# A change to a kernel

A Trainium2 kernel in Tile for eight cores. Each change is traced through the code before it is run; then its result is given, and at the end why.

## The inputs

From the reference program:

~~~python
kernel_name = 'mk_flamingo_gated_d1_seqx_r4_4439c9'
~~~

The reference program's inputs, by name, type and shape, before any split over the cores:

~~~text
x: bfloat16 [4, 512, 512]
ctx_2048: bfloat16 [4, 512, 512]
g_xattn: bfloat16 [1]
g_ffn: bfloat16 [1]
L0_ffn_Wa: bfloat16 [512, 1536]
L0_ffn_Wp: bfloat16 [512, 512]
L0_ffn_w_std: bfloat16 [16]
L0_ffn_w_rec: bfloat16 [16]
~~~

## The kernel

This version passes the check below.

~~~python
import contextlib
import functools
import numpy as np
import ml_dtypes
import concourse.bass as bass
from concourse import mybir
from concourse.libnrt import PhysicalAddress, get_dma_mask_from_physical, logical_to_physical_core_id
ALU = mybir.AluOpType
ACT = mybir.ActivationFunctionType
AX = mybir.AxisListType
BF = mybir.dt.bfloat16
F16 = mybir.dt.float16
F32 = mybir.dt.float32
I32 = mybir.dt.int32
I16 = mybir.dt.int16
POOL = mybir.EngineType.Pool
SP = mybir.EngineType.SP
SUM_LO, SUM_HI = 1e-28, 1e28
RND = float(1.5 * 2**30)
def input_shard_spec():
    return {
        "x": (("core_a", "core_b"), None, None),
        "ctx_2048": (("core_a", "core_b"), "hbm", None),
    }
def _const_table():
    t = np.zeros((128, 512), np.float32)
    p = np.arange(128)
    t[:, 0:128] = np.eye(128)
    t[:, 128:256] = p[:, None] <= p[None, :]
    for h in range(16):
        mine = p // 32 == h % 4
        t[h, 256:384] = mine & (p % 32 < 24)
        t[h, 384:512] = mine & (p % 32 >= 24)
    return t.astype(ml_dtypes.bfloat16)
def _half_table():
    t = np.zeros((2, 16, 10), np.float32)
    for m in range(2):
        for i in range(8):
            t[m, 8 * m + i, i // 4] = 1.0
            t[m, 8 * m + i, 2 + i] = 1.0
    return t.reshape(32, 10).astype(ml_dtypes.bfloat16)
@functools.cache
def _phys(logical, node):
    return logical_to_physical_core_id(logical, node, trn_type="TRN2")
@functools.cache
def _mask(a, b):
    return get_dma_mask_from_physical(a, b)
def _route(arm, r):
    lg = arm.logical
    dst = _phys(lg - lg % 8 + r, arm.node_id_4)
    pa = PhysicalAddress.from_phys(dst)
    m = _mask(arm.pa.phys, dst)
    return dict(pid=pa.pnc, routing_id=pa.rid, dma_engine_mask=m), bin(m).count("1")
def kernel(tc, ins, outs):
    nc = tc.nc
    v, s, g, pe = nc.vector, nc.scalar, nc.gpsimd, nc.tensor
    out = outs[0]
    ctab = nc.inline_tensor(_const_table(), name="ctab")
    htab = nc.inline_tensor(_half_table(), name="htab")
    s.preload_act_table_set("natural_log_exp_and_others")
    h = nc.sync.snap(nc.sync.partition_id() % 2)
    with tc.sbuf_pool(name="sb", bufs=1) as sb, tc.psum_pool(name="ps", bufs=1) as ps:
        def psA(dt=F32, shape=(128, 512)):
            return ps.tile(list(shape), dt, tag="A", bufs=6, name="A")
        def psO(dt, shape):
            return ps.tile(list(shape), dt, tag="O", bufs=2, name="O")
        def T(shape, dt, name):
            return sb.tile(list(shape), dt, name=name)
        wqr = T([128, 2, 4, 256], BF, "wqr")
        xnr = [T([128, 2, 4, 128], BF, f"xnr{a}") for a in range(2)]
        xr = T([128, 2, 2, 256], BF, "xr")
        yr = [T([128, 2, 2, 256], BF, "yrA"), T([128, 2, 2, 128], BF, "yrC"), T([128, 2, 2, 128], BF, "yrD")]
        ev01 = [T([128, 8, 256], BF, f"ev{t}") for t in range(2)]
        ev = [[T([128, 2, 256], BF, f"ev{t}{b}") for b in range(4)] for t in (2, 3)]
        flags = T([1, 8, 32], F32, "flags")
        cb = T([128, 512], BF, "cb")
        hs = T([16, 10], BF, "hs")
        xt = T([128, 2, 512], BF, "xt")
        ct = T([128, 2, 512], BF, "ct")
        wqk = T([128, 4, 2, 192], BF, "wqk")
        wlo = T([128, 4, 2, 64], BF, "wlo")
        wv = T([128, 4, 256], BF, "wv")
        wp = T([128, 4, 256], BF, "wp")
        gg = T([128, 2], BF, "gg")
        wsr = T([16, 2], BF, "wsr")
        c_in = ins["ctx_2048"][0].rearrange("(j p) d -> j p d", p=128)
        x_in = ins["x"][0].rearrange("(a two p) d -> two a p d", two=2, p=128)
        wa_in = ins["L0_ffn_Wa"].rearrange("(k p) c -> p k c", p=128)
        for j in range(2):
            s.dma_start(out=ct[:, j], in_=c_in[j])
        s.dma_start(out=cb[:], in_=ctab[:])
        for a in range(2):
            nc.sync.dma_start(out=xt[:, a], in_=x_in[bass.ds(h, 1), a][0])
        nc.sync.dma_start(out=gg[:, 0:1], in_=ins["g_xattn"][:].unsqueeze(0).to_broadcast([128, 1]))
        nc.sync.dma_start(out=gg[:, 1:2], in_=ins["g_ffn"][:].unsqueeze(0).to_broadcast([128, 1]))
        nc.sync.dma_start(out=wsr[:, 0:1], in_=ins["L0_ffn_w_std"][:].unsqueeze(1))
        nc.sync.dma_start(out=wsr[:, 1:2], in_=ins["L0_ffn_w_rec"][:].unsqueeze(1))
        nc.sync.dma_start(out=hs[:], in_=htab.rearrange("(h p) c -> h p c", h=2)[bass.ds(h, 1)][0])
        for i in range(2):
            nc.sync.dma_start(out=wlo[:, :, i], in_=wa_in[:, :, 1280 + 128 * i:1408 + 128 * i][:, :, bass.ds(h * 64, 64)])
        for i in range(2):
            nc.sync.dma_start(out=wqk[:, :, i], in_=wa_in[:, :, 384 * i:384 * i + 384][:, :, bass.ds(h * 192, 192)])
        nc.sync.dma_start(out=wv[:], in_=wa_in[:, :, 768:1280][:, :, bass.ds(h * 256, 256)])
        ident = cb[:, 0:128]
        cst = T([128, 4], F32, "cst")
        v.memset(cst[:, 1:2], 1e-5)
        VA = T([128, 4, 8, 33], BF, "VA")
        g.memset(VA[:, :, :, 32:33], 1.0)
        tg = T([128, 2], F32, "tg")
        tg1 = T([128, 1], F32, "tg1")
        with tc.collective(
            replica_groups=[list(range(8))], sems=18,
            shared_outs=[wqr[:], flags[:], xr[:], *[t[:] for t in (*xnr, *yr, *ev01, *ev[0], *ev[1])]],
        ) as cc:
            def send(parts, engines=(POOL,)):
                for arm in tc.SwitchCoreId(list(engines)):
                    k = arm.logical % 8
                    total = {}
                    for sem, dst, src, r, acq in parts(k & 1, k):
                        kw, inc = _route(arm, r)
                        cc.remote_dma(dst, src, remote_sem=cc.sems[sem], **kw)
                        total.setdefault(sem, [0, acq])[0] += inc
                    for sem, (inc, acq) in total.items():
                        cc.wait_inc(cc.sems[sem], inc, acquire=[acq])
            ms = contextlib.ExitStack()
            ms.enter_context(tc.manual_schedule(engines={mybir.EngineType.DVE, mybir.EngineType.Activation, mybir.EngineType.PE, POOL}))
            am = T([128, 8], BF, "am")
            am1 = T([8, 1], F32, "am1")
            amB = T([8, 128], BF, "amB")
            wq, wdq = (T([128, 4, 2], F32, n) for n in ("wq", "wdq"))
            wh = T([128, 4, 2, 128], F16, "wh")
            wo = T([128, 4, 2, 128], BF, "wo")
            st = T([128, 4, 6], F32, "st")
            mv = T([128, 2, 2], F32, "mv")
            nm = T([128, 2], F32, "nm")
            rs = T([128, 2], F32, "rs")
            xm = T([128, 2, 512], F32, "xm")
            ax, xs, xq, xdq = (T([128, 2, 4], F32, n) for n in ("ax", "xs", "xq", "xdq"))
            xh = T([128, 2, 512], F16, "xh")
            xb = T([128, 2, 512], BF, "xb")
            u16 = T([16, 1], F32, "u16")
            uB = T([16, 128], BF, "uB")
            u8 = T([128, 8], F32, "u8")
            wc = T([16, 2], F32, "wc")
            r16 = T([16, 2, 2], BF, "r16")
            qs = T([128, 2], F32, "qs")
            wh8 = T([128, 4, 2, 8, 32], BF, "wh8")
            df = T([128, 4, 8, 8], F32, "df")
            b4 = lambda ap: ap.rearrange("p (b c) -> p b c", b=4)
            f4 = lambda ap: ap.rearrange("p k j c -> p (k j) c")
            bc = lambda ap: ap.rearrange("p k j -> p (k j)").unsqueeze(2).to_broadcast([128, 4, 128])
            hd = lambda ap: ap.rearrange("p k (h d) -> p k h d", h=8)
            def busy(n):
                scr = psO(F32, (128, 512))
                for _ in range(n):
                    pe.matmul(scr[:], lhsT=ident, rhs=cb[:], start=True, stop=True)
            idle = [0]
            def warm(tile):
                n, flat = idle[0], tile[:]
                idle[0] = 0
                if len(flat.shape) > 2:
                    flat = flat.rearrange("p a b -> p (a b)") if len(flat.shape) == 3 else flat.rearrange("p a b c -> p (a b c)")
                w = flat.shape[1]
                while n >= 64:
                    c = min(w, n, 512)
                    if tile.dtype == BF:
                        c = 128
                        pe.transpose(flat[:, 0:128], cb[:, 128:256], ident)
                    else:
                        pe.matmul(flat[:, 0:c], lhsT=ident, rhs=cb[:, 0:c], start=True, stop=True)
                    n -= c
            def rnd(ap):
                w = ap.bitcast(I16)
                v.tensor_scalar(out=w, in0=w, scalar1=RND, scalar2=RND, op0=ALU.add, op1=ALU.subtract)
            def deq_x(eng, a):
                eng.tensor_tensor(out=b4(xb[:, a]), in0=b4(xh[:, a]), in1=xdq[:, a].unsqueeze(2).to_broadcast([128, 4, 128]), op=ALU.mult)
            def center(a):
                s.activation(out=xm[:, a], in_=xt[:, a], func=ACT.Identity, bias=nm[:, a:a + 1])
            def amax_x(a):
                v.tensor_reduce(out=ax[:, a], in_=b4(xm[:, a]), axis=AX.X, op=ALU.max, apply_absolute_value=True)
            g.tensor_scalar(out=u16[:], in0=wsr[:, 1:2], scalar1=0.1, scalar2=None, op0=ALU.is_gt)
            g.tensor_scalar(out=wc[:], in0=wsr[:], scalar1=1e-8, scalar2=None, op0=ALU.max)
            g.tensor_copy(out=uB[:], in_=u16[:].to_broadcast([16, 128]))
            for i in range(2):
                g.tensor_scalar(out=r16[:, i], in0=hs[:, 0:2], scalar1=wc[:, i:i + 1], scalar2=None, op0=ALU.mult)
            xqT = T([128, 2, 4, 128], BF, "xqT")
            x1 = T([128, 2, 512], BF, "x1")
            xn = T([128, 2, 512], BF, "xn")
            xno = T([128, 2, 4, 128], BF, "xno")
            st2 = T([128, 3, 6], F32, "st2")
            mv2 = T([128, 2, 2], F32, "mv2")
            rs2 = T([128, 2], F32, "rs2")
            nb = T([128, 1], F32, "nb")
            bank = {}
            def ctx_amax(j):
                v.tensor_reduce(out=am[:, 4 * j:4 * j + 4], in_=b4(ct[:, j]), axis=AX.X, op=ALU.max, apply_absolute_value=True)
            def turn_ctx(j):
                if j == 0:
                    bank["w"] = [psA(BF, (128, 2, 2, 128)) for _ in range(2)]
                for kb in range(4):
                    pe.transpose(bank["w"][kb // 2][:, kb % 2, j], ct[:, j, kb * 128:kb * 128 + 128], ident)
            def turn_amax():
                bank["am"] = amT = psA(BF, (8, 128))
                pe.transpose(amT[:], am[:], ident)
            def block_amax():
                v.tensor_reduce(out=am1[:], in_=bank["am"][:], axis=AX.X, op=ALU.max)
            def spread_amax():
                v.tensor_copy(out=amB[:], in_=am1[:].to_broadcast([8, 128]))
            def share_amax():
                bank["amP"] = amP = psA(F32, (128, 8))
                pe.matmul(amP[:], lhsT=amB[:], rhs=cb[0:8, 0:8], start=True, stop=True)
                busy(8)
            def ctx_dequant_scale():
                v.tensor_scalar(out=wdq[:].rearrange("p k j -> p j k"), in0=bank["amP"][:].rearrange("p (j k) -> p j k", j=2),
                                scalar1=1e-6, scalar2=256.0 / 448.0, op0=ALU.max, op1=ALU.mult)
            def ctx_quant_scale():
                v.reciprocal(out=wq[:], in_=wdq[:])
            def ctx_scale():
                v.tensor_tensor(out=f4(wh[:, 0:2]), in0=f4(bank["w"][0][:]), in1=bc(wq[:, 0:2]), op=ALU.mult)
            def ctx_scale_act(kb):
                for j in range(2):
                    s.activation(out=wh[:, kb, j], in_=bank["w"][1][:, kb - 2, j], func=ACT.Copy, scale=wq[:, kb, j:j + 1])
            def ctx_dequant(eng, kb):
                if eng == "POOL":
                    g.tensor_tensor(out=wo[:, kb], in0=wh[:, kb], in1=wdq[:, kb].unsqueeze(2).to_broadcast([128, 2, 128]), op=ALU.mult)
                else:
                    for j in range(2):
                        scaled(eng, wo[:, kb, j], wh[:, kb, j], wdq[:, kb, j:j + 1])
            def exchange_ctx():
                flat = wo[:].rearrange("p k j c -> p (k j c)")
                send(lambda m, k: [(0, wqr[:, m].rearrange("p k c -> p (k c)"), flat, r, wqr[:]) for r in (k ^ 1, k)])
            def load_wp():
                s.activation(out=wp[:, 0, 0:1], in_=wo[:, 3, 0, 0:1], func=ACT.Copy)
                nc.sync.dma_start(out=wp[:], in_=ins["L0_ffn_Wp"].rearrange("(k p) c -> p k c", p=128)[:, :, bass.ds(h * 256, 256)])
            def tanh_exp():
                s.activation(out=tg[:], in_=gg[:], func=ACT.Exp, scale=2.0)
            def tanh_add():
                v.tensor_scalar(out=tg[:], in0=tg[:], scalar1=1.0, scalar2=None, op0=ALU.add)
            def tanh_inv():
                v.reciprocal(out=tg[:], in_=tg[:])
            def tanh_end():
                v.tensor_scalar(out=tg[:], in0=tg[:], scalar1=-2.0, scalar2=1.0, op0=ALU.mult, op1=ALU.add)
            def tanh_scaled():
                v.tensor_scalar(out=tg1[:], in0=tg[:, 0:1], scalar1=256.0 / 448.0, scalar2=None, op0=ALU.mult)
            def swap_bits():
                bank["pu"] = pu = psO(F32, (128, 8))
                pe.matmul(pu[:], lhsT=uB[:], rhs=hs[:, 2:10], start=True, stop=True)
            def col_scales():
                bank["psc"] = psc = psO(F32, (128, 2))
                for i in range(2):
                    pe.matmul(psc[:], lhsT=cb[0:16, 256 + 128 * i:384 + 128 * i], rhs=r16[:, i], start=i == 0, stop=i == 1)
            def swap_bits_out():
                s.activation(out=u8[:], in_=bank["pu"][:], func=ACT.Copy)
            def col_scales_out():
                s.activation(out=qs[:], in_=bank["psc"][:], func=ACT.Copy, scale=float(1 / np.sqrt(32.0)))
            def head_weights():
                ql, kl = hd(wlo[:, :, 0]), hd(wlo[:, :, 1])
                ub = u8[:].unsqueeze(1).unsqueeze(3).to_broadcast([128, 4, 8, 8])
                g.tensor_tensor(out=df[:], in0=kl, in1=ql, op=ALU.subtract)
                g.tensor_copy(out=wh8[:, :, 0, :, 0:24], in_=hd(wqk[:, :, 0]))
                g.tensor_copy(out=wh8[:, :, 1, :, 0:24], in_=hd(wqk[:, :, 1]))
                g.tensor_tensor(out=df[:], in0=df[:], in1=ub, op=ALU.mult)
                for i in (1, 0):
                    g.tensor_tensor(out=wh8[:, :, i, :, 24:32], in0=(ql, kl)[i], in1=df[:], op=(ALU.add, ALU.subtract)[i])
            def stats(a):
                v.bn_stats(out=st[:, a], in_=xt[:, a])
            def moments(a):
                v.bn_aggr(out=mv[:, a], in_=st[:, a])
            def minus_mean(a):
                v.tensor_scalar(out=nm[:, a:a + 1], in0=mv[:, a, 0:1], scalar1=-1.0, scalar2=None, op0=ALU.mult)
            def rstd_ln(a):
                s.activation(out=rs[:, a:a + 1], in_=mv[:, a, 1:2], func=ACT.Ln, bias=cst[:, 1:2])
            def rstd_exp(a):
                s.activation(out=rs[:, a:a + 1], in_=rs[:, a:a + 1], func=ACT.Exp, scale=-0.5)
            def act_scale(a):
                v.tensor_scalar(out=xs[:, a], in0=ax[:, a], scalar1=rs[:, a:a + 1], scalar2=1e-4, op0=ALU.mult, op1=ALU.max)
            def act_inv(a):
                v.reciprocal(out=xq[:, a], in_=xs[:, a])
            def act_quant_scale(a):
                v.tensor_scalar(out=xq[:, a], in0=xq[:, a], scalar1=rs[:, a:a + 1], scalar2=448.0 / 256.0, op0=ALU.mult, op1=ALU.mult)
            def act_dequant_scale(a):
                v.tensor_scalar(out=xdq[:, a], in0=xs[:, a], scalar1=tg1[:], scalar2=None, op0=ALU.mult)
            def act_quant(a):
                v.tensor_tensor(out=b4(xh[:, a]), in0=b4(xm[:, a]), in1=xq[:, a].unsqueeze(2).to_broadcast([128, 4, 128]), op=ALU.mult)
            def turn_x(a, e):
                bank["x", a, e] = transposes(xb[:, a], e)
            def turn_x_out(eng, a, e):
                dst, src = xqT[:, a, 2 * e:2 * e + 2], bank["x", a, e][:]
                s.activation(out=dst, in_=src, func=ACT.Copy) if eng == "ACT" else v.tensor_copy(out=dst, in_=src)
            p1s = {}
            def start_x1(a):
                p1s[a] = [psA(F32, (128, 256)) for _ in range(2)] if a == 0 else [psA()]
                w = 512 // len(p1s[a])
                for b, p in enumerate(p1s[a]):
                    pe.matmul(p[:], lhsT=ident, rhs=xt[:, a, w * b:w * b + w], start=True, stop=False)
            def xattn(a, b):
                for kb in range(4):
                    pe.matmul(p1s[a][b][:], lhsT=xqT[:, a, kb], rhs=wqr[:, b, kb] if a == 0 else wqr[:, :, kb], start=False, stop=kb == 3)
            def stats2(a, b):
                v.bn_stats(out=st2[:, 2 * a + b], in_=p1s[a][b][:])
            def moments2(a):
                v.bn_aggr(out=mv2[:, a], in_=st2[:, 0:2] if a == 0 else st2[:, 2])
            def rstd2_ln(a):
                s.activation(out=rs2[:, a:a + 1], in_=mv2[:, a, 1:2], func=ACT.Ln, bias=cst[:, 1:2])
            def rstd2_exp(a):
                s.activation(out=rs2[:, a:a + 1], in_=rs2[:, a:a + 1], func=ACT.Exp, scale=-0.5)
            def shift2():
                v.tensor_scalar(out=nb[:], in0=mv2[:, 0, 0:1], scalar1=rs2[:, 0:1], scalar2=-1.0, op0=ALU.mult, op1=ALU.mult)
            def norm2(a, b):
                w = 512 // len(p1s[a])
                dst, src = xn[:, a, w * b:w * b + w], p1s[a][b][:]
                if b == 0:
                    v.tensor_scalar(out=dst, in0=src, scalar1=mv2[:, a, 0:1], scalar2=rs2[:, a:a + 1], op0=ALU.subtract, op1=ALU.mult)
                else:
                    s.activation(out=dst, in_=src, func=ACT.Identity, scale=rs2[:, a:a + 1], bias=nb[:])
            def x1_out(a, b):
                w = 512 // len(p1s[a])
                s.activation(out=x1[:, a, w * b:w * b + w], in_=p1s[a][b][:], func=ACT.Copy)
            def transposes(src, e):
                pt = psA(BF, (128, 2, 128))
                warm(pt)
                for kb in range(2):
                    pe.transpose(pt[:, kb], src[:, (2 * e + kb) * 128:(2 * e + kb) * 128 + 128], ident)
                return pt
            def turn2(a, e):
                bank["n", a, e] = transposes(xn[:, a], e)
            def turn2_out(eng, a, e):
                dst, src = xno[:, a, 2 * e:2 * e + 2], bank["n", a, e][:]
                s.activation(out=dst, in_=src, func=ACT.Copy) if eng == "ACT" else v.tensor_copy(out=dst, in_=src)
            def exchange_xn(a):
                fl = lambda ap: ap.rearrange("p k c -> p (k c)")
                send(lambda m, k: [(1 + a, fl(xnr[a][:, m]), fl(xno[:, a]), r, xnr[a][:]) for r in (k ^ 1, k)])
            KT = T([128, 2, 2, 256], BF, "KT")
            QT = T([128, 2, 2, 256], BF, "QT")
            def proj_qk(a, i, gi):
                bank["qk", a, i, gi] = pk = psA(F32, (128, 256))
                warm(pk)
                for kt in range(4):
                    pe.matmul(pk[:], lhsT=wh8[:, kt, i, 4 * gi:4 * gi + 4].rearrange("p h d -> p (h d)"),
                              rhs=xnr[a][:, :, kt], start=kt == 0, stop=kt == 3)
            def evac_qk(eng, a, i, gi):
                pk = bank.pop(("qk", a, i, gi))
                if i == 1:
                    dst = KT[:, a, gi]
                    s.activation(out=dst, in_=pk[:], func=ACT.Copy) if eng == "ACT" else v.tensor_copy(out=dst, in_=pk[:])
                else:
                    scaled(eng, QT[:, a, gi], pk[:], qs[:, gi:gi + 1])
            def scaled(eng, dst, src, by):
                if eng == "ACT":
                    s.activation(out=dst, in_=src, func=ACT.Copy, scale=by)
                else:
                    v.tensor_scalar(out=dst, in0=src, scalar1=by, scalar2=None, op0=ALU.mult)
            def proj_v(a, j):
                bank["v", a, j] = pv = psA(F32, (128, 256))
                warm(pv)
                for kt in range(4):
                    pe.matmul(pv[:], lhsT=xnr[a][:, j, kt], rhs=wv[:, kt], start=kt == 0, stop=kt == 3)
            def evac_v(eng, a, j):
                pv = bank.pop(("v", a, j))
                scaled(eng, VA[:, 2 * a + j, :, 0:32], pv[:].rearrange("p (h d) -> p h d", h=8), tg[:, 1:2])
            CH = [(0, 1), (2,), (3,)]
            NT = [2, 1, 1]
            yb = [T([128, 2, NT[c], 128], BF, f"yb{c}") for c in range(3)]
            yo = [T([128, NT[c], 2, 128], BF, f"yo{c}") for c in range(3)]
            RL = T([128, 32], F32, "RL")
            rl = [RL[:, a:b].rearrange("p (g t h) -> p g t h", g=2, h=4) for a, b in ((0, 16), (16, 24), (24, 32))]
            def blocks(c):
                col, runs, at = 0, [], {}
                for j in range(CH[c][-1] + 1):
                    t0 = max(j, CH[c][0])
                    runs.append((j, t0, col))
                    for t in range(t0, CH[c][-1] + 1):
                        at[j, t] = col
                        col += 128
                return runs, at, col
            steps = [(c, q) for c in range(3) for q in range(4)]
            probs = {}
            def scores(k):
                c, q = steps[k]
                runs, at, w = blocks(c)
                bank["s", k] = two = [psA(), psA()]
                warm(two[0])
                for j, t0, col in runs:
                    n_t = CH[c][-1] + 1 - t0
                    for e in range(2):
                        gi, hh = (2 * q + e) // 4, (2 * q + e) % 4
                        rows = slice(32 * hh, 32 * hh + 32)
                        pe.matmul(two[e][:, col:col + 128 * n_t], lhsT=KT[rows, j // 2, gi, 128 * (j % 2):128 * (j % 2) + 128],
                                  rhs=QT[rows, t0 // 2, gi, 128 * (t0 % 2):128 * (t0 % 2) + 128 * n_t],
                                  start=True, stop=True, tile_position=(32 * hh, 0))
            def expo(k, e):
                w = blocks(steps[k][0])[2]
                probs[k, e] = P = sb.tile([128, 512], BF, tag="P", bufs=24, name="P")
                s.activation(out=P[:, 0:w], in_=bank["s", k][e][:, 0:w], func=ACT.Exp)
            def mask(k, e):
                c, P = steps[k][0], probs[k, e]
                w = blocks(c)[2]
                dg = P[:, 0:w].rearrange("p (b c) -> p b c", c=128)
                dg = dg[:, 0:3:2] if c == 0 else dg[:, w // 128 - 1:w // 128]
                v.tensor_tensor(out=dg, in0=dg, in1=cb[:, 128:256].unsqueeze(1).to_broadcast([128, NT[c], 128]), op=ALU.mult)
            def pv(k, e):
                c, q = steps[k]
                n, P = 2 * q + e, probs.pop((k, e))
                gi, hh = n // 4, n % 4
                at = blocks(c)[1]
                if ("o", c, gi) not in bank:
                    bank["o", c, gi] = psO(F32, (128, NT[c], 4, 33))
                    warm(bank["o", c, gi])
                O = bank["o", c, gi]
                for i, t in enumerate(CH[c]):
                    for j in range(t + 1):
                        pe.matmul(O[:, i, hh], lhsT=P[:, at[j, t]:at[j, t] + 128], rhs=VA[:, j, n], start=j == 0, stop=j == t)
            def inverse(c, gi):
                v.reciprocal(out=rl[c][:, gi], in_=bank["o", c, gi][:, :, :, 32])
            def normalize(c, gi):
                v.tensor_tensor(out=yb[c][:, gi].rearrange("p t (h d) -> p t h d", h=4), in0=bank["o", c, gi][:, :, :, 0:32],
                                in1=rl[c][:, gi].unsqueeze(3).to_broadcast([128, NT[c], 4, 32]), op=ALU.mult)
            def turn_y(c, gi):
                bank["y", c, gi] = py = psO(BF, (128, NT[c], 128))
                warm(py)
                for i in range(NT[c]):
                    pe.transpose(py[:, i], yb[c][:, gi, i], ident)
            def y_out(eng, c, gi):
                src = bank["y", c, gi][:]
                s.activation(out=yo[c][:, :, gi], in_=src, func=ACT.Copy) if eng == "ACT" else v.tensor_copy(out=yo[c][:, :, gi], in_=src)
            def exchange_y(c):
                f = lambda ap: ap.rearrange("p a b -> p (a b)") if NT[c] == 1 else ap.rearrange("p a b -> p (a b)")
                src = yo[c][:].rearrange("p t g c -> p (t g c)")
                send(lambda m, k: [(4 + c, f(yr[c][:, m]), src, r, yr[c][:]) for r in (k ^ 1, k)])
            def project(t):
                c = max(t - 1, 0)
                y = yr[c][:].rearrange("p m a b -> p m (a b)").rearrange("p m (t g c) -> p m t g c", t=NT[c], g=2)
                bank["po", t] = po = psA(F32, (128, 256))
                warm(po)
                pe.matmul(po[:], lhsT=ident, rhs=xr[:, t // 2, t % 2], start=True, stop=False)
                for gi in range(4):
                    pe.matmul(po[:], lhsT=y[:, gi // 2, t - CH[c][0], gi % 2], rhs=wp[:, gi], start=False, stop=gi == 3)
            def slot(t, k):
                return ev01[t][:, k] if t < 2 else ev[t - 2][k // 2][:, k % 2]
            def result(eng, t):
                po = bank.pop(("po", t))
                if eng == "ACT":
                    s.activation(out=slot(t, 0), in_=po[:], func=ACT.Copy)
                elif eng == "DVE":
                    v.tensor_copy(out=slot(t, 0), in_=po[:])
                else:
                    v.tensor_copy(out=slot(t, 0)[:, 0:128], in_=po[:, 0:128])
                    s.activation(out=slot(t, 0)[:, 128:256], in_=po[:, 128:256], func=ACT.Copy)
            scrap = T([1, 4], BF, "scrap")
            def gather(t):
                for arm in tc.SwitchCoreId([POOL, SP]):
                    k = arm.logical % 8
                    inc = [bin(_mask(_phys(arm.logical - k + r, arm.node_id_4), _phys(arm.logical - k, arm.node_id_4))).count("1") for r in range(8)]
                    if k:
                        kw, _ = _route(arm, 0)
                        cc.remote_dma(slot(t, k), slot(t, 0), remote_sem=cc.sems[7 + t if t < 2 else 4 * t + 1 + k // 2], **kw)
                        for b in range(4):
                            nc.sync.dma_start(out=scrap[0:1, b:b + 1], in_=ctab[0:1, b:b + 1])
                    elif t < 2:
                        cc.wait_inc(cc.sems[7 + t], sum(inc[1:]), acquire=[ev01[t][:]])
                        for b in range(4):
                            nc.sync.dma_start(out=out[b, 128 * t:128 * t + 128], in_=ev01[t][:, 2 * b:2 * b + 2].rearrange("p m c -> p (m c)"))
                    else:
                        for b in range(4):
                            cc.wait_inc(cc.sems[4 * t + 1 + b], sum(inc[max(1, 2 * b):2 * b + 2]), acquire=[ev[t - 2][b][:]])
                            nc.sync.dma_start(out=out[b, 128 * t:128 * t + 128], in_=ev[t - 2][b][:].rearrange("p m c -> p (m c)"))
            def sums_flag():
                ok = T([128, 2, 32], BF, "ok")
                g.tensor_scalar(out=ok[:, 0], in0=RL[:], scalar1=SUM_LO, scalar2=None, op0=ALU.is_ge)
                g.tensor_scalar(out=ok[:, 1], in0=RL[:], scalar1=SUM_HI, scalar2=None, op0=ALU.is_le)
                good = psO(F32, (1, 32))
                for i in range(2):
                    pe.matmul(good[:], lhsT=VA[:, 0, 0, 32:33], rhs=ok[:, i], start=i == 0, stop=i == 1)
                fl = T([1, 32], F32, "fl")
                v.tensor_copy(out=fl[:], in_=good[:])
                inc = cc.remote_dma_broadcast_einops(flags[:], fl[:], remote_sem=cc.sems[17], repeat="R p f -> S p R f")
                cc.wait_inc(cc.sems[17], inc, acquire=[flags[:]])
            def recompute_if_unsafe():
                worst = T([1, 1], I32, "worst")
                v.tensor_reduce(out=worst[:], in_=flags[:].rearrange("p r f -> p (r f)"), axis=AX.X, op=ALU.min)
                n_ok = nc.values_load(worst[0:1, 0:1], min_val=0, max_val=256,
                                      skip_runtime_bounds_check_because="it is a count of at most 256 by construction")
                with tc.If(n_ok < 256):
                    exact_softmax()
            def exact_softmax():
                keep = T([128, 2, 128], F32, "keep")
                kp = psA(BF, (128, 128))
                pe.transpose(kp[:], cb[:, 128:256], ident)
                v.tensor_copy(out=keep[:, 0], in_=kp[:])
                v.tensor_scalar(out=keep[:, 1], in0=kp[:], scalar1=1.0, scalar2=3e38, op0=ALU.subtract, op1=ALU.mult)
                wpf = T([128, 4, 512], BF, "wpf")
                nc.sync.dma_start(out=wpf[:], in_=ins["L0_ffn_Wp"].rearrange("(k p) c -> p k c", p=128))
                yt = T([128, 4, 256], BF, "yt")
                mine_all = T([128, 4, 512], BF, "mine_all")
                every = T([128, 8, 2048], BF, "every")
                QK = T([128, 8, 2, 512], BF, "QK")
                own = T([128, 4], F32, "own")
                for i in range(4):
                    v.tensor_reduce(out=own[:, i:i + 1], in_=ident[:, 32 * i:32 * i + 32], axis=AX.X, op=ALU.max)
                halves = lambda ap: ap.rearrange("p (a c) -> p a c", a=2)
                for n in range(8):
                    v.tensor_scalar(out=halves(QK[:, n, 0]), in0=QT[:, :, n // 4], scalar1=own[:, n % 4:n % 4 + 1], scalar2=None, op0=ALU.mult)
                    v.tensor_copy(out=halves(QK[:, n, 1]), in_=KT[:, :, n // 4])
                qk = T([128, 2, 512], BF, "qk")
                vh = T([128, 4, 33], BF, "vh")
                yh = T([128, 4, 32], BF, "yh")
                Sm = T([128, 512], F32, "Sm")
                mx = T([128, 2], F32, "mx")
                Pt = T([128, 512], BF, "Pt")
                PT = T([128, 4, 128], BF, "PT")
                with tc.For_i(0, 8) as n:
                    v.tensor_copy(out=qk[:].rearrange("p i c -> p (i c)"), in_=QK[:].rearrange("p n i c -> p n (i c)")[:, bass.ds(n, 1)][:, 0])
                    v.tensor_copy(out=vh[:], in_=VA[:, :, bass.ds(n, 1)][:, :, 0])
                    for t in range(4):
                        w = 128 * t + 128
                        S = psA()
                        pe.matmul(S[:, 0:w], lhsT=qk[:, 0, 128 * t:w], rhs=qk[:, 1, 0:w], start=True, stop=True)
                        if t > 0:
                            v.tensor_copy(out=Sm[:, 0:128 * t], in_=S[:, 0:128 * t])
                        v.tensor_tensor(out=Sm[:, 128 * t:w], in0=S[:, 128 * t:w], in1=keep[:, 0], op=ALU.mult)
                        v.tensor_tensor(out=Sm[:, 128 * t:w], in0=Sm[:, 128 * t:w], in1=keep[:, 1], op=ALU.add)
                        v.tensor_reduce(out=mx[:, 0:1], in_=Sm[:, 0:w], axis=AX.X, op=ALU.max)
                        v.tensor_scalar(out=mx[:, 0:1], in0=mx[:, 0:1], scalar1=-1.0, scalar2=None, op0=ALU.mult)
                        s.activation(out=Pt[:, 0:w], in_=Sm[:, 0:w], func=ACT.Exp, bias=mx[:, 0:1])
                        tr = psA(BF, (128, 4, 128))
                        for j in range(t + 1):
                            pe.transpose(tr[:, j], Pt[:, 128 * j:128 * j + 128], ident)
                        v.tensor_copy(out=PT[:, 0:t + 1], in_=tr[:, 0:t + 1])
                        O = psO(F32, (128, 33))
                        for j in range(t + 1):
                            pe.matmul(O[:], lhsT=PT[:, j], rhs=vh[:, j], start=j == 0, stop=j == t)
                        v.reciprocal(out=mx[:, 1:2], in_=O[:, 32:33])
                        v.tensor_scalar(out=yh[:, t], in0=O[:, 0:32], scalar1=mx[:, 1:2], scalar2=None, op0=ALU.mult)
                    v.tensor_copy(out=yt[:].rearrange("p t (n d) -> p t n d", n=8)[:, :, bass.ds(n, 1)][:, :, 0], in_=yh[:])
                for gi in range(2):
                    py = psA(BF, (128, 4, 128))
                    for t in range(4):
                        pe.transpose(py[:, t], yt[:, t, 128 * gi:128 * gi + 128], ident)
                    v.tensor_copy(out=mine_all[:, gi], in_=py[:].rearrange("p t c -> p (t c)"))
                v.tensor_copy(out=mine_all[:, 2:4], in_=x1[:])
                with tc.collective(replica_groups=[list(range(8))], shared_outs=[every[:]], sems=1) as c2:
                    inc = c2.remote_dma_broadcast_einops(every[:], mine_all[:].rearrange("p a b -> p (a b)"),
                                                         remote_sem=c2.sems[0], repeat="R p f -> S p R f")
                    c2.wait_inc(c2.sems[0], inc, acquire=[every[:]])
                eb = T([128, 2, 4, 512], BF, "eb")
                o = T([128, 4, 512], BF, "o")
                with tc.For_i(0, 4) as b:
                    v.tensor_copy(out=eb[:].rearrange("p m a c -> p (m a c)"),
                                  in_=every[:].rearrange("p (b m) f -> p b (m f)", m=2)[:, bass.ds(b, 1)][:, 0])
                    for t in range(4):
                        po = psA()
                        for gi in range(4):
                            pe.matmul(po[:], lhsT=eb[:, gi // 2, gi % 2, 128 * t:128 * t + 128], rhs=wpf[:, gi],
                                      start=gi == 0, stop=gi == 3)
                        v.tensor_tensor(out=o[:, t], in0=po[:], in1=eb[:, t % 2, 2 + t // 2], op=ALU.add)
                    nc.sync.dma_start(out=out[bass.ds(b, 1)][0].rearrange("(t p) d -> p t d", p=128), in_=o[:])
            def exchange_x1():
                send(lambda m, k: [(3, xr[:, a, m], x1[:, a, 256 * (r & 1):256 * (r & 1) + 256], r, xr[:])
                                   for a in range(2) for r in (k ^ 1, k)])
            ctx_amax(0)
            ctx_amax(1)
            turn_ctx(0)
            stats(0)
            start_x1(0)
            turn_amax()
            turn_ctx(1)
            stats(1)
            start_x1(1)
            tanh_exp()
            moments(0)
            block_amax()
            rstd_ln(0)
            minus_mean(0)
            tanh_add()
            spread_amax()
            center(0)
            moments(1)
            tanh_inv()
            share_amax()
            minus_mean(1)
            tanh_end()
            ctx_dequant_scale()
            tanh_scaled()
            rstd_ln(1)
            ctx_quant_scale()
            amax_x(0)
            center(1)
            ctx_scale()
            rstd_exp(1)
            ctx_scale_act(2)
            amax_x(1)
            rstd_exp(0)
            ctx_scale_act(3)
            rnd(wh[:, 0:2])
            act_scale(0)
            rnd(wh[:, 3:4])
            ctx_dequant("POOL", 0)
            ctx_dequant("ACT", 1)
            act_inv(0)
            act_dequant_scale(0)
            col_scales()
            act_quant_scale(0)
            swap_bits()
            rnd(wh[:, 2:3])
            ctx_dequant("POOL", 3)
            act_quant(0)
            col_scales_out()
            ctx_dequant("ACT", 2)
            act_scale(1)
            rnd(xh[:, 0])
            swap_bits_out()
            busy(5)
            load_wp()
            exchange_ctx()
            head_weights()
            act_dequant_scale(1)
            deq_x(v, 0)
            act_inv(1)
            turn_x(0, 1)
            act_quant_scale(1)
            turn_x(0, 0)
            turn_x_out("ACT", 0, 1)
            act_quant(1)
            turn_x_out("ACT", 0, 0)
            xattn(0, 1)
            rnd(xh[:, 1])
            deq_x(v, 1)
            xattn(0, 0)
            stats2(0, 1)
            turn_x(1, 0)
            turn_x(1, 1)
            stats2(0, 0)
            turn_x_out("ACT", 1, 1)
            turn_x_out("DVE", 1, 0)
            moments2(0)
            xattn(1, 0)
            rstd2_ln(0)
            rstd2_exp(0)
            shift2()
            norm2(0, 0)
            norm2(0, 1)
            stats2(1, 0)
            idle[0] = 222
            turn2(0, 0)
            x1_out(0, 0)
            turn2(0, 1)
            turn2_out("ACT", 0, 0)
            turn2_out("DVE", 0, 1)
            x1_out(0, 1)
            moments2(1)
            exchange_xn(0)
            rstd2_ln(1)
            rstd2_exp(1)
            norm2(1, 0)
            idle[0] = 2094
            proj_qk(0, 0, 1)
            x1_out(1, 0)
            proj_qk(0, 1, 0)
            evac_qk("ACT", 0, 0, 1)
            exchange_x1()
            proj_qk(0, 1, 1)
            evac_qk("DVE", 0, 1, 0)
            proj_qk(0, 0, 0)
            evac_qk("DVE", 0, 1, 1)
            turn2(1, 0)
            turn2(1, 1)
            evac_qk("DVE", 0, 0, 0)
            scores(2)
            turn2_out("ACT", 1, 1)
            turn2_out("DVE", 1, 0)
            proj_v(0, 0)
            expo(2, 0)
            exchange_xn(1)
            scores(3)
            expo(2, 1)
            mask(2, 0)
            scores(0)
            evac_v("DVE", 0, 0)
            expo(3, 0)
            proj_v(0, 1)
            mask(2, 1)
            expo(0, 0)
            mask(3, 0)
            scores(1)
            expo(3, 1)
            evac_v("DVE", 0, 1)
            proj_qk(1, 0, 0)
            expo(1, 0)
            mask(0, 0)
            mask(3, 1)
            pv(2, 0)
            expo(1, 1)
            pv(3, 0)
            pv(0, 0)
            evac_qk("DVE", 1, 0, 0)
            pv(2, 1)
            proj_qk(1, 1, 1)
            expo(0, 1)
            mask(1, 0)
            mask(1, 1)
            proj_qk(1, 0, 1)
            mask(0, 1)
            evac_qk("ACT", 1, 1, 1)
            pv(0, 1)
            pv(1, 0)
            pv(1, 1)
            evac_qk("DVE", 1, 0, 1)
            pv(3, 1)
            proj_v(1, 0)
            inverse(0, 1)
            inverse(0, 0)
            normalize(0, 1)
            scores(11)
            evac_v("ACT", 1, 0)
            normalize(0, 0)
            scores(10)
            expo(11, 0)
            turn_y(0, 0)
            scores(7)
            expo(10, 0)
            y_out("DVE", 0, 0)
            turn_y(0, 1)
            mask(11, 0)
            proj_v(1, 1)
            expo(7, 1)
            y_out("DVE", 0, 1)
            mask(10, 0)
            expo(10, 1)
            proj_qk(1, 1, 0)
            exchange_y(0)
            mask(7, 1)
            evac_v("DVE", 1, 1)
            expo(11, 1)
            scores(6)
            mask(10, 1)
            evac_qk("DVE", 1, 1, 0)
            pv(10, 0)
            expo(7, 0)
            pv(10, 1)
            mask(11, 1)
            pv(11, 0)
            scores(8)
            expo(6, 1)
            mask(7, 0)
            pv(11, 1)
            expo(6, 0)
            scores(9)
            mask(6, 1)
            inverse(2, 1)
            expo(8, 1)
            project(1)
            mask(6, 0)
            normalize(2, 1)
            expo(9, 0)
            mask(8, 1)
            project(0)
            expo(8, 0)
            result("DVE", 1)
            mask(9, 0)
            expo(9, 1)
            gather(1)
            turn_y(2, 1)
            mask(8, 0)
            scores(5)
            result("DVE", 0)
            y_out("ACT", 2, 1)
            pv(8, 0)
            mask(9, 1)
            pv(8, 1)
            expo(5, 0)
            pv(9, 0)
            scores(4)
            expo(5, 1)
            pv(9, 1)
            mask(5, 0)
            pv(6, 0)
            pv(7, 0)
            expo(4, 0)
            gather(0)
            pv(6, 1)
            inverse(2, 0)
            pv(7, 1)
            mask(5, 1)
            normalize(2, 0)
            expo(4, 1)
            inverse(1, 1)
            mask(4, 0)
            idle[0] = 292
            turn_y(2, 0)
            normalize(1, 1)
            mask(4, 1)
            idle[0] = 145
            pv(4, 0)
            y_out("DVE", 2, 0)
            pv(5, 0)
            pv(4, 1)
            turn_y(1, 1)
            exchange_y(2)
            pv(5, 1)
            y_out("ACT", 1, 1)
            inverse(1, 0)
            normalize(1, 0)
            idle[0] = 739
            turn_y(1, 0)
            y_out("DVE", 1, 0)
            project(3)
            exchange_y(1)
            result("ACT", 3)
            gather(3)
            idle[0] = 606
            project(2)
            result("ACT", 2)
            gather(2)
            sums_flag()
            ms.close()
        recompute_if_unsafe()
~~~

## The check

Each version is built for the chip and then run in the instruction-level simulator with its race detector on. The run must end, and the outputs must be finite and agree with the reference within bounds. A version can fail by a data race, a semaphore race, a deadlock, NaN or inf, wrong values, a read of memory that it has not written, or a refusal by the build. The simulator fills memory that was never written with NaN and refuses most reads of bytes that still belong to an earlier tile. Tile gives a tile its slot at its first write; tiles of one tag take their slots in the order in which the code first writes them, while other ready work may be reordered; a deadlock over slots is found when the kernel is built.

## Change 1, to the kernel above

~~~diff
--- before.py
+++ after.py
@@ -109,16 +109,23 @@
         tg = T([128, 2], F32, "tg")
         tg1 = T([128, 1], F32, "tg1")
         with tc.collective(
-            replica_groups=[list(range(8))], sems=18,
+            replica_groups=[list(range(8))], sems=19,
             shared_outs=[wqr[:], flags[:], xr[:], *[t[:] for t in (*xnr, *yr, *ev01, *ev[0], *ev[1])]],
         ) as cc:
+            SENT = 18
+            sent = {}
+            def all_sent():
+                for arm in tc.SwitchCoreId([POOL]):
+                    cc.wait_inc(cc.sems[SENT], sent[arm.logical], block_collective=True,
+                                acquire_for_writing=[a[:] for a in (wo, xno, x1, *yo, *ev01, ev[0][0], ev[1][0])])
             def send(parts, engines=(POOL,)):
                 for arm in tc.SwitchCoreId(list(engines)):
                     k = arm.logical % 8
                     total = {}
                     for sem, dst, src, r, acq in parts(k & 1, k):
                         kw, inc = _route(arm, r)
-                        cc.remote_dma(dst, src, remote_sem=cc.sems[sem], **kw)
+                        cc.remote_dma(dst, src, remote_sem=cc.sems[sem], local_sem=cc.sems[SENT], **kw)
+                        sent[arm.logical] = sent.get(arm.logical, 0) + inc
                         total.setdefault(sem, [0, acq])[0] += inc
                     for sem, (inc, acq) in total.items():
                         cc.wait_inc(cc.sems[sem], inc, acquire=[acq])
@@ -452,8 +459,9 @@
                     k = arm.logical % 8
                     inc = [bin(_mask(_phys(arm.logical - k + r, arm.node_id_4), _phys(arm.logical - k, arm.node_id_4))).count("1") for r in range(8)]
                     if k:
-                        kw, _ = _route(arm, 0)
-                        cc.remote_dma(slot(t, k), slot(t, 0), remote_sem=cc.sems[7 + t if t < 2 else 4 * t + 1 + k // 2], **kw)
+                        kw, n = _route(arm, 0)
+                        sent[arm.logical] += n
+                        cc.remote_dma(slot(t, k), slot(t, 0), remote_sem=cc.sems[7 + t if t < 2 else 4 * t + 1 + k // 2], local_sem=cc.sems[SENT], **kw)
                         for b in range(4):
                             nc.sync.dma_start(out=scrap[0:1, b:b + 1], in_=ctab[0:1, b:b + 1])
                     elif t < 2:
@@ -812,5 +820,6 @@
             result("ACT", 2)
             gather(2)
             sums_flag()
+            all_sent()
             ms.close()
         recompute_if_unsafe()
~~~

### Trace

1. The diff, in order.
- `sems=18` becomes `sems=19`, and `SENT = 18` names the new index.
- `sent = {}` is a Python count per `arm.logical`.
- `all_sent()` puts one `wait_inc` per core arm on Pool, on `cc.sems[18]`, with `block_collective=True` and `acquire_for_writing` over `wo`, `xno`, `x1`, three `yo`, two `ev01`, `ev[0][0]` and `ev[1][0]`.
- `send` gives each `remote_dma` a `local_sem=cc.sems[SENT]` and adds its `inc` to `sent`.
- `gather` does the same in its `k != 0` arm, with `n` from `_route(arm, 0)`.
- `all_sent()` is called after `sums_flag()`, before `ms.close()`. No tile, bank, tag or shape changes.

2. Does index 18 collide with a semaphore in use? `exchange_ctx` takes 0, `exchange_xn` 1 and 2, `exchange_x1` 3, `exchange_y` 4, 5 and 6. Gathers 0 and 1 take `7 + t`, so 7 and 8. Gather 2 takes `4 * t + 1 + k // 2`, which is 9 to 12, and gather 3 takes 13 to 16. The flags take 17. Index 18 is the nineteenth and is free. The Trainium skill's overview gives 256 semaphores on the core, of which some are reserved; one more is likely no space matter here.

3. Are the names in `all_sent` bound when it runs? `wo` is made after `ms.enter_context`, `xno` and `x1` further down, `yo` just before `RL`; `ev01` and `ev` precede the collective. `all_sent` is a closure called near the end of the block, just before `ms.close()`, so all are bound. `yo` has three tiles, `ev01` two, and `ev[0][0]`, `ev[1][0]` are tiles. `a[:]` is valid on each.

4. Does `sent` have a key before `sent[arm.logical] += n`? The first `gather` traced is `gather(1)`. `exchange_ctx`, both `exchange_xn`, `exchange_x1` and `exchange_y(0)` precede it, and each runs `send`, which uses `sent.get(arm.logical, 0)`. The keys exist for every arm, provided both switches run over the same cores, which is how the kernel already uses `arm.logical` in both.

5. Does the awaited total equal what arrives? For core `k = 1`: `exchange_ctx` issues 2 transfers (`r` in 0, 1). The two `exchange_xn` issue 4. `exchange_x1` loops two `a` and two `r`, so 4. The three `exchange_y` issue 6. That is 16 from `send`. The gathers for `t` = 1, 0, 3, 2 add 4, so 20 transfers. Each adds the popcount of its own mask to `sent`, and each names SENT exactly once.
Core 0 takes no `if k` arm: 16 transfers, and its wait covers 16. Core 7 repeats core 1 with `r` in 6, 7 and gathers to 0. With a full mask the maximum would be 20 times 16, or 320.
The open point is whether `local_sem` rises by the mask's popcount, as `remote_sem` does in the lines that already wait on `inc`. The lines inside `remote_dma` are left out. The Trainium skill's DMA page describes each participating engine's last descriptor as posting a +1, which agrees with a count per engine in the mask, but the page speaks of ordinary completions.

6. Can different increments meet the SENT wait? Increments come from up to 20 transfers in flight together, and the page warns that shared semaphores make an intermediate value meaningless: a threshold below the full total could be met by a later transfer's early engines. Here there is only one wait per core, at the end, at the sum of everything. No partial threshold exists, and no later transfer raises SENT. A total can be reached only when every share of every transfer has posted. Nothing clears SENT in the kernel between. The question closes by the single full-count wait.

7. Could an uncounted transfer feed SENT? `sums_flag` uses `remote_dma_broadcast_einops(flags[:], fl[:], remote_sem=cc.sems[17], ...)` with no `local_sem`, and its source `fl` is not in the acquired list. It neither raises SENT nor is claimed to be finished by it. The fallback's broadcast belongs to `c2`, another collective.

8. Can the wait hang? It stands on Pool, behind the flags broadcast and its wait on 17. Every counted transfer was issued earlier in the traced order, Pool being among the manually scheduled engines. Each transfer depends on sources that DVE, ACT or Pool wrote earlier, such as `slot(t, 0)` from `result("ACT", 2)`. `gather(2)` precedes `all_sent()`, and no producer of its source waits on `all_sent`. On core 0 the output DMAs on SP wait on semaphores 7 to 16, raised by the peers' gathers, which precede the peers' own SENT waits. Peers do not wait for core 0's SENT. No cycle is visible.

9. Does `acquire_for_writing` introduce an unordered access? It writes no bytes; it states that the tiles may be written again. After the block, `exact_softmax` reads `x1` into `mine_all[:, 2:4]`, a read. `QT`, `KT` and `VA` are not in the list. On core 0, `ev01[0]` and `ev[0][0]` are also read by the SP output DMAs, and SP's reads wait for nothing on Pool's last step.

10. Does the list cover what is sent? Sources are `wo`, `xno`, `x1`, `yo[0..2]` and `slot(t, 0)`, which is `ev01[0]`, `ev01[1]`, `ev[0][0]`, `ev[1][0]`. Ten tiles, all listed. For the self transfers (`r == k`) the local and remote semaphores sit on one core but are different indices, so counts 0 to 6 keep their values.

11. Are the neighbours on Pool disturbed? Before `all_sent` come the two `ok` operations and the flags transfer with its wait; after it `ms.close()`, then the flag reduction on DVE, the load of `n_ok` and the `tc.If` with the fallback. The extra wait delays Pool and perhaps the collective's end. No PSUM operand is added for Pool, and no numeric line is touched, so values cannot move.

12. Weighing. No certain fault was met. The riskiest new access is the SENT wait, closed by `sent[arm.logical]` adding exactly the `inc` or `n` of each `remote_dma` that names SENT, with one wait at the full sum. What remains is the unseen builder's handling of `local_sem`, `block_collective` and `acquire_for_writing` on shared tiles. The forecast is that the version passes with unchanged values.

Verdict before the run: it passes the check (chance of passing: 77 in 100).

### Result

The version deadlocked.

~~~text
concourse.bass_interp.DeadlockException: Deadlock detected!
 Core 2 deadlocked waiting for Sem119 (collective_18_88), sem=320 is_ge 1280 in instruction I-37206
 Core 2 deadlocked waiting for Sem97 (barrier_Pool_Activation_PE_DVE_SP_release), sem=0 is_ge 1 in instruction I-37734
~~~

## Trying a fix

The message says that on core 2 the SENT wait (index 18) asks for 1280 and holds 320; its second line, an unreleased barrier, follows. Core 2 issues 16 transfers in `send` and 4 in `gather`, and 20 times 16 is the 320 that arrived. A mask adds at most 16, so 1280 needs 80 additions: four per transfer. `_phys(lg, arm.node_id_4)` shows that a core is named by logical number and node, so the switch likely traces one arm per node for each number. The change's `sent[arm.logical]` sums all four arms; one core executes one. The repair has to keep one total per arm, at all three uses of `sent`; dividing by four would assume equal masks. `total` and `inc` are already made anew in each arm.

~~~diff
--- before.py
+++ after.py
@@ -117,5 +117,5 @@
             def all_sent():
                 for arm in tc.SwitchCoreId([POOL]):
-                    cc.wait_inc(cc.sems[SENT], sent[arm.logical], block_collective=True,
+                    cc.wait_inc(cc.sems[SENT], sent[arm.logical, arm.node_id_4], block_collective=True,
                                 acquire_for_writing=[a[:] for a in (wo, xno, x1, *yo, *ev01, ev[0][0], ev[1][0])])
             def send(parts, engines=(POOL,)):
@@ -126,5 +126,5 @@
                         kw, inc = _route(arm, r)
                         cc.remote_dma(dst, src, remote_sem=cc.sems[sem], local_sem=cc.sems[SENT], **kw)
-                        sent[arm.logical] = sent.get(arm.logical, 0) + inc
+                        sent[arm.logical, arm.node_id_4] = sent.get((arm.logical, arm.node_id_4), 0) + inc
                         total.setdefault(sem, [0, acq])[0] += inc
                     for sem, (inc, acq) in total.items():
@@ -461,5 +461,5 @@
                     if k:
                         kw, n = _route(arm, 0)
-                        sent[arm.logical] += n
+                        sent[arm.logical, arm.node_id_4] += n
                         cc.remote_dma(slot(t, k), slot(t, 0), remote_sem=cc.sems[7 + t if t < 2 else 4 * t + 1 + k // 2], local_sem=cc.sems[SENT], **kw)
                         for b in range(4):
~~~

With the pair as key, core 2 waits for 320, which the failed run already reached. Core 0's arms total 256, and the join pads them up to 320, so unequal arms are no new deadlock. The risk is a second fault behind the first: a race on the padded count, or on the blocking wait beside the flags collective. The patch alters only the awaited totals, so the values should hold. Chance of passing: 85 in 100.

The patched version passed the check.

The run confirms the pair as key: no wait hangs and no race or wrong value is reported, though the patched version was not run on a chip. It cures the fault and gives up nothing of the change. The three hunks were tested only together. The switch's lines are left out, so several arms for one logical number were inferred from `_phys(lg, arm.node_id_4)` and the factor of four. The pass bears this out, since adding `arm.node_id_4` to the key changes a total only if arms of one `arm.logical` differ in it. No other printed count that feeds a wait is carried from one arm to the next.

## Why change 1 failed

The deciding rule is arithmetic from the code and message: an awaited count must not exceed what arrives on the semaphore, and on core 2 only the executing arm's transfers raise SENT before the wait. A Python dict filled while the arms are traced does not separate them unless its key does. Before the change no awaited count was carried from one arm to the next, because `total = {}` and `inc` are made afresh inside each.

The threshold is compiled into the program, so a chip would hang too (not run); the Trainium skill's page on hangs lists unsatisfiable semaphore waits as a usual cause.

The trace in hindsight. Step 5 went wrong. It counted the transfers of one arm correctly, then took `sent[arm.logical]` to hold that number, without asking how many traced arms write the same key. Its "its wait covers 16" for core 0 is therefore false. Step 4 checked only that the key exists, which hides repeated addition.

Step 8's "Every counted transfer was issued earlier" is false, since the transfers of the other nodes' arms are counted but never issued by this core. Step 6's "at the sum of everything" has the same fault: the threshold lies above all that the core's own transfers post, so it is never reached. Step 12 repeated the error in its reason for calling the SENT wait closed.

Steps 8 and 11 also put a wait on 17 on Pool. Without `block_collective`, `cc.wait_inc` itself holds no engine here, and this core's later accesses to the acquired buffers wait for the count. Step 11's "delays Pool" should read that Pool is held for good.

The printed code showed the second coordinate: `_route` and `gather` both pass `arm.node_id_4` to `_phys`, so `arm.logical` does not identify an arm. The doubt in step 5 over what `local_sem` adds is answered by the failed run, whose value fits 16 per transfer, and the patched version's pass agrees.

To carry over. When a Python counter outlives a `SwitchCoreId` loop and later becomes a wait threshold, check that its key separates every traced arm, node included, and recompute the count for the one arm a core executes.
